# A change to a kernel

A Trainium2 kernel in raw Bass. Each change is traced through the code before it is run; then its result is given, and at the end why.

## The inputs

From the reference program:

~~~python
kernel_name = 'mk_gnn_preln_d2_gnn_r8_1e8d78'
~~~

The reference program's inputs, by name, type and shape:

~~~text
x: float32 [3750, 256]
src: int32 [120000]
dst: int32 [120000]
edge_type_8: int32 [120000]
L0_gnn_conv_weights: float32 [8, 4, 256, 64]
L0_gnn_attn_l: float32 [8, 4, 64]
L0_gnn_attn_r: float32 [8, 4, 64]
L0_gnn_h_bias: float32 [256]
L1_gnn_basis: float32 [4, 256, 256]
L1_gnn_comp: float32 [8, 4]
L1_gnn_loop_w: float32 [256, 256]
L1_gnn_h_bias: float32 [256]
L1_gnn_ln_gamma: float32 [256]
L1_gnn_ln_beta: float32 [256]
~~~

## The kernel

This version passes the check below. Parts that the changes do not touch are left out, as marked.

~~~python
from contextlib import ExitStack
import concourse.bass as bass
import numpy as np
from concourse import mybir
N, E, D, NREL, NH, HD = 3750, 120000, 256, 8, 4, 64
NB = 30
TAIL = N - (NB - 1) * 128
PAIRS = (E + NB * 255) // 256
CH = 2 * PAIRS
G = 32
KT = -(-CH // 128)
PAD = KT * 128 - CH
# ... lines 13 to 18 left out
ENT = 2 * NB + 3
# ... lines 20 to 34 left out
CUTS = 15
# ... lines 36 to 40 left out
AX = mybir.AxisListType.X
VE, SE, SYE = mybir.EngineType.DVE, mybir.EngineType.Activation, mybir.EngineType.SP
def program(nc, x, src, dst, et, w0, al, ar, hb0, basis, comp, loopw, hb1, gam, bet, out):
# ... lines 44 to 58 left out
    with ctx:
# ... lines 60 to 65 left out
        X = sb("X", [128, NB, D])
# ... lines 67 to 98 left out
        IDX = sb("IDX", [128, 130])
        before, ident, after = IDX[:, 0:128], IDX[:, 1:129], IDX[:, 2:130]
# ... lines 101 to 131 left out
        kid = sb("kid", [128, KT])
# ... lines 133 to 148 left out
        bkc = sb("bkc", [128, KT])
        blc = sb("blc", [128, KT])
# ... lines 151 to 159 left out
        t61 = E61[:, 0:KT * ENT].rearrange("p (t e) -> p t e", e=ENT)
        end61, base61, rank61, blk61 = (E61[:, KT * ENT + ENT * i:KT * ENT + ENT * i + ENT] for i in range(4))
        off1 = sb("off1", [128, KT])
        offi1 = sb("offi1", [128, KT], I32)
        lo1 = sb("lo1", [128, KT])
# ... lines 165 to 200 left out
        PB = [ctx.enter_context(nc.psum_tensor(f"PB{i}", [128, 512], F32)) for i in range(8)]
# ... lines 202 to 204 left out
        def sort_if_needed(e):
# ... lines 206 to 224 left out
            def piece(i, second):
                link, done = chain(q_c[second], i * (28 if second else 26))
                e.dma_start(di, dst[bass.ds(i * ER, ER)].rearrange("(p o) -> p o", o=1)).then_inc(q_l[second], 16)
                e.dma_start(dr, dst[bass.ds(i * ER, ER)].rearrange("(o q) -> o q", o=1).to_broadcast([ER, ER]))\
# ... lines 229 to 257 left out
            with e.If(e.value_load(flag[0:1, 0:1], min_val=0, max_val=E) > 0):
# ... lines 259 to 279 left out
                e.dma_start(eq[:, 0:ER], rtot.rearrange("(o q) -> o q", o=1).to_broadcast([ER, ER])).then_inc(q_0, 16)
# ... lines 281 to 290 left out
        s_zero, s_const, s_ve, s_sd, s_nm = (sem(f"s_{n}") for n in ("zero", "const", "ve", "sd", "nm"))
        s_wm, s_wh, s_wx, s_fm, s_fr = (sem(f"s_{n}") for n in ("wm", "wh", "wx", "fm", "fr"))
        s_h, s_tr, s_hm, s_hi, s_lo = (sem(f"s_{n}") for n in ("h", "tr", "hm", "hi", "lo"))
        s_mm, s_e0, s_ev, s_tl = (sem(f"s_{n}") for n in ("mm", "e0", "ev", "tl"))
        s_key, s_pad, s_minus, s_cn, s_cs, s_flag = (sem(f"s_{n}") for n in ("key", "pad", "minus", "cn", "cs", "flag"))
        s_off, s_bkc, s_bt, s_blk, s_loc, s_pt, s_kt = (sem(f"s_{n}") for n in ("off", "bkc", "bt", "blk", "loc", "pt", "kt"))
        s_m, s_w1p, s_er, s_dp, s_nx, s_mt, s_mr = (sem(f"s_{n}") for n in ("m", "w1p", "er", "dp", "nx", "mt", "mr"))
        s_sc, s_ty, s_es, s_oh, s_pick, s_eg = (sem(f"s_{n}") for n in ("sc", "ty", "es", "oh", "pick", "eg"))
        s_e2, s_et, s_pk, s_row, s_cf, s_cc = (sem(f"s_{n}") for n in ("e2", "et", "pk", "row", "cf", "cc"))
        s_z, s_fx, s_mx, s_zr, s_xr, s_wt, s_fm1, s_ff, s_ef = (
            sem(f"s_{n}") for n in ("z", "fx", "mx", "zr", "xr", "wt", "fm1", "ff", "ef"))
        s_sr, s_pair, s_add, s_acc, s_o1, s_ge, s_pl = (
            sem(f"s_{n}") for n in ("sr", "pair", "add", "acc", "o1", "ge", "pl"))
        s_sg = sem("s_sg")
        o_dve, o_act, o_pool = (sem(f"o_{n}") for n in ("dve", "act", "pool"))
        d_x = [sem(f"d_x{i}") for i in range(6)]
        d_e = [sem(f"d_e{i}") for i in range(4)]
        d_w = [sem(f"d_w{i}") for i in range(4)]
        d_a = [sem(f"d_a{i}") for i in range(2)]
        d_m = sem("d_m")
        d_b = sem("d_b")
        d_key = sem("d_key")
        s_prm, s_xn, s_ht, s_own = (sem(f"s_{n}") for n in ("prm", "xn", "ht", "own"))
        d_xb, d_xn = ([sem(f"d_{n}{i}") for i in range(2)] for n in ("xb", "xn"))
        d_st = [sem(f"d_st{j}") for j in range(4)]
        d_back, d_hb = sem("d_back"), sem("d_hb")
        d_el = sem("d_el")
        d_w1 = sem("d_w1s")
        d_off = sem("d_off")
        d_dlt, d_qd, d_mk = (sem(f"d_{n}") for n in ("dlt", "qd", "mk"))
        d_tab = [sem(f"d_tab{i}") for i in range(2)]
        d_gm, d_gq = sem("d_gm"), sem("d_gq")
        d_dlb = [sem(f"d_dlb{i}") for i in range(2)]
        d_typ = sem("d_typ")
        d_ty = [sem(f"d_ty{i}") for i in range(2)]
        d_fe = [[sem(f"d_fe{i}{j}") for j in range(4)] for i in range(2)]
        d_wj = sem("d_wj")
        d_out = sem("d_out")
        d_rows = sem("d_rows")
# ... lines 330 to 339 stand in the diff
        def norm_of(b):
            return next(i for i, (a, c) in enumerate(NORMS) if b < c) + 1
        def hx_of(b, i):
            return HXA[:, i, b, :] if b < ND else HX[:, i, b % 2, :]
        def product_no(b, j):
            if b < ND:
                return 4 * b + j + 1 if j < 4 else 4 * ND + b + 1
            return 5 * b + j + 1
        def reuses_hx(b):
            return b >= ND + 2
        def pair_no(g, q):
            return (GROUPS[g][0] - PAD) // 2 + q
        def units_before(k):
            return sum(a < k for a, n in UNITS)
        def units_of(g):
            k0, n = GROUPS1[g]
            return range(units_before(k0), units_before(k0 + n))
        def quarters(g):
            return -(-GROUPS[g][1] // 8)
        def batch_no(g, c):
            return sum(quarters(i) for i in range(g)) + c // 8
        def halves(g):
            return 2 if GROUPS[g][1] > 4 else 1
        def scored(g, half):
            return sum(halves(i) for i in range(g)) + half + 1
        def all_scored(g):
            return scored(g, halves(g) - 1)
        def mask_loads(g):
            return 1 if GROUPS[g][1] == G else 4
        def added_in_turn(g):
            return 0 if GROUPS[g][1] <= 8 else 9 if g == NG - 1 else 4
        def cuts(g):
            return (6, 10, 14) if g == NG - 1 else (5, 8, 11)
        def landed(layer, g, k):
# ... lines 374 to 434 left out
        def _(sp):
# ... lines 436 to 443 left out
            for a, t in enumerate((al, ar)):
                sp.dma_start(ALR[a], t.rearrange("(o r) h d -> o (r h d)", o=1).to_broadcast([128, 2048])).then_inc(d_a[a], 16)
# ... lines 446 to 510 left out
            def load_targets(g):
                k0, n = GROUPS[g]
                sp.dma_start(DLB[:, g % 2, 0:n, :].rearrange("p k e -> p (k e)"),
                             dlt[k0:k0 + n, :].rearrange("(o k) e -> o (k e)", o=1).to_broadcast([128, n * 128])
                             ).then_inc(d_dlb[g % 2], 16)
            def load_types(g):
                k0, n = GROUPS[g]
                a = -(-n // 8)
                sp.dma_start(TY[0:32 * a, g % 2, 0:128 * n // a],
                             typ[k0:k0 + n, :].rearrange("(a k) e -> a (k e)", a=a).unsqueeze(1).to_broadcast([a, 32, 128 * n // a])
# ... lines 521 to 527 left out
            def load_steps(g):
                k0, n = GROUPS[g]
                sp.dma_start(QQ[0:4 * n, 1:128],
                             qd[k0:k0 + n, :].unsqueeze(0).to_broadcast([4, n, 127])).then_inc(d_gq, 16)
# ... lines 532 to 566 left out
            sp.dma_start(HB0[:, :], hb0.rearrange("(o n) -> o n", o=1).to_broadcast([128, D])).then_inc(d_hb, 16)
# ... lines 568 to 588 left out
            for i, t in ((2, gam), (3, bet)):
                sp.dma_start(rows[:, i, :], t.rearrange("(o n) -> o n", o=1).to_broadcast([128, D])).then_inc(d_rows, 16)
# ... lines 591 to 612 left out
        def _(pool):
# ... lines 614 to 628 left out
            pool.iota(kid[:, :], [[128, KT]], base=0, channel_multiplier=1,
                      allow_small_or_imprecise_dtypes=True).then_inc(*o.of())
            pool.wait_ge(*o.last())
            pool.affine_select(out=ident[:, :], in_=ident[:, :], compare_op=ALU.not_equal, fill=1.0,
# ... lines 633 to 639 left out
            pool.dma_start(cmp_[:, :], comp.rearrange("(o r) b -> o (r b)", o=1).to_broadcast([128, 32])).then_inc(d_m, 16)
# ... lines 641 to 712 left out
            pool.tensor_tensor(TD[:, :, :], TD[:, :, :], lo1[:, :].unsqueeze(2).to_broadcast([128, KT, 128]),
# ... lines 714 to 722 left out
        def _(dv):
# ... lines 724 to 727 left out
            dv.tensor_copy(idb[:, :], ident[:, :]).then_inc(*o.of())
            dv.tensor_copy(pid[:, 0:1], kid[:, 0:1]).then_inc(*o.of())
# ... lines 730 to 737 left out
            def norm_scale(a, b, no):
                dv.wait_ge(*o.last())
                dv.tensor_scalar(ve[:, a:b], mv[:, a:b, 1], 1e-5, None, ALU.add).then_inc(*o.of(s_ve))
                dv.wait_ge(s_sd, no)
                dv.reciprocal(rs[:, a:b], sd[:, a:b]).then_inc(*o.of())
                dv.wait_ge(*o.last())
                dv.scalar_tensor_tensor(nmr[:, a:b], mv[:, a:b, 0], -1.0, rs[:, a:b], ALU.mult,
                                        ALU.mult).then_inc(*o.of(s_nm))
# ... lines 746 to 751 left out
            def first_norm(i):
                a, b = NORMS[i]
                for k in range(a, b):
                    first_stats(k)
                norm_scale(a, b, i + 1)
# ... lines 757 to 763 left out
            def remainder(b):
                s = b % 2
                t = PB[6 + s][:, 0:256]
                dv.wait_ge(s_tr, b + 1)
                if b > 1:
                    dv.wait_ge(s_hi, b - 1)
                dv.wait_ge(*o.last(2))
                dv.tensor_scalar(H0[:, s, :].bitcast(I32), t.bitcast(I32), UPPER, None,
                                 ALU.bitwise_and).then_inc(*o.of(s_hm))
                if reuses_hx(b):
                    dv.wait_ge(s_mm, product_no(b - 2, 4))
                dv.wait_ge(*o.last())
                dv.tensor_tensor(hx_of(b, 1), t, H0[:, s, :], ALU.subtract).then_inc(*o.of(s_lo))
            def fold(i):
# ... lines 778 to 781 left out
                dv.tensor_reduce(wel[:, c, w:w + 16], PRD[:, n].rearrange("p (n d) -> p n d", d=HD), AX,
# ... lines 783 to 787 left out
                    dv.wait_ge(d_tab[s], stores(b))
                dv.wait_ge(*o.last(2))
                if b >= ND:
                    dv.tensor_copy(STF[:, s, 0:CW], PB[0][:, 0:CW]).then_inc(*o.of(s_e0))
                else:
                    dv.tensor_copy(ST[:, s, 0:2, 0:D], PB[0][:, :].rearrange("p (r f) -> p r f", r=2)).then_inc(*o.of(s_e0))
            def units_first():
                def on(ins):
                    ins.then_inc(*o.of())
                    dv.wait_ge(*o.last())
                def over_chunks(t):
                    return t.unsqueeze(1).to_broadcast([128, KT, ENT])
                ones_, twos = slice(1, NB + 1), slice(NB + 2, 2 * NB + 2)
                dv.wait_ge(*o.last())
                on(dv.tensor_scalar(nbf[:, :], rct[:, :], 127.0, None, ALU.add))
                on(dv.tensor_copy(nbi[:, :], nbf[:, :]))
                on(dv.tensor_scalar(nbi[:, :], nbi[:, :], 7, None, ALU.arith_shift_right))
                on(dv.tensor_copy(nch[:, :], nbi[:, :]))
                on(dv.tensor_scalar(nbi[:, :], nbi[:, :], 1, 1, ALU.arith_shift_right, ALU.logical_shift_left))
                on(dv.tensor_copy(nbf[:, :], nbi[:, :]))
                on(dv.tensor_tensor_scan(inc[:, :], nbf[:, :], zer[:, :], 0.0, ALU.add, ALU.add))
                on(dv.tensor_tensor(bse[:, :], inc[:, :], nbf[:, :], ALU.subtract))
                on(dv.tensor_scalar(inc[:, :], inc[:, :], float(TWOS), None, ALU.min))
                on(dv.tensor_scalar(bse[:, :], bse[:, :], float(TWOS), None, ALU.min))
                on(dv.tensor_scalar(end61[:, twos], inc[:, :], float(G), None, ALU.add))
                on(dv.tensor_tensor(nbf[:, :], inc[:, :], bse[:, :], ALU.subtract))
                on(dv.tensor_scalar(bse[:, :], bse[:, :], float(G), None, ALU.add))
                on(dv.scalar_tensor_tensor(base61[:, twos], bse[:, :], -128.0, rst[:, :], ALU.mult, ALU.add))
                yield
                on(dv.tensor_tensor(nch[:, :], nch[:, :], nbf[:, :], ALU.subtract))
                on(dv.tensor_tensor_scan(end61[:, ones_], nch[:, :], zer[:, :], float(UNITS[0][0]), ALU.add, ALU.add))
                on(dv.tensor_tensor(inc[:, :], end61[:, ones_], nch[:, :], ALU.subtract))
                on(dv.tensor_tensor(inc[:, :], nbf[:, :], inc[:, :], ALU.subtract))
                on(dv.scalar_tensor_tensor(base61[:, ones_], inc[:, :], 128.0, rst[:, :], ALU.mult, ALU.add))
# ... lines 822 to 835 stand in the diff
                on(dv.tensor_reduce(off1[:, :], t61, AX, ALU.add))
                yield
                localize()
                yield
                types_of_edges()
                yield
                move_tiles(0)
                on(dv.scalar_tensor_tensor(off1[:, :], kid[:, :], 128.0, off1[:, :], ALU.mult, ALU.add))
                on(dv.tensor_scalar(off1[:, :], off1[:, :], float(E), None, ALU.min))
                on(dv.tensor_copy(offi1[:, :], off1[:, :]))
                on(dv.tensor_tensor(t61, over_chunks(iob[:, 0:ENT]), of_chunk, ALU.is_equal))
                on(dv.tensor_tensor(t61, t61, over_chunks(rank61), ALU.mult))
                yield
                move_tiles(1)
                dv.tensor_reduce(bkc[:, :], t61, AX, ALU.add).then_inc(*o.of(s_bkc))
                dv.wait_ge(*o.last())
                on(dv.tensor_tensor(t61, over_chunks(iob[:, 0:ENT]), of_chunk, ALU.is_equal))
                on(dv.tensor_tensor(t61, t61, over_chunks(blk61), ALU.mult))
                yield
                move_tiles(2)
                on(dv.tensor_reduce(lo1[:, :], t61, AX, ALU.add))
                on(dv.tensor_scalar(lo1[:, :], lo1[:, :], 128.0, None, ALU.mult))
                dv.tensor_scalar(nbi[:, :], prm[:, :], 128.0, None, ALU.mult).then_inc(*o.of(s_prm))
                yield
                move_tiles(3)
                yield
                dv.wait_ge(s_bt, 2)
                dv.wait_ge(*o.last())
                on(dv.tensor_scalar(unit_at[:, 0:64], PB[5][0:KT, 384:512:2], float(ROW0), None, ALU.mult))
                on(dv.tensor_scalar(unit_at[:, 64:64 + G], PB[5][0:KT, 384:384 + G], float(ROW0), None, ALU.mult))
            def localize():
                dv.wait_ge(d_off, 16 * 2 * KT)
                dv.wait_ge(*o.last(2))
                dv.tensor_tensor(TL[:, :, :], TD[:, :, :], lo[:, :].unsqueeze(2).to_broadcast([128, KT, 128]),
# ... lines 870 to 885 left out
            def ranks():
                def on(ins):
                    ins.then_inc(*o.of())
                    dv.wait_ge(*o.last())
                def over_ranks(t):
                    return t[:, 0:NB - 1].unsqueeze(1).to_broadcast([128, NB - 1, NB - 1])
                def down(t):
                    return t[:, 0:NB - 1].unsqueeze(2).to_broadcast([128, NB - 1, NB - 1])
# ... lines 894 to 898 left out
                on(dv.tensor_reduce(nch[:, 0:NB - 1], gt29, AX, ALU.add))
                yield
                on(dv.tensor_tensor(is29, over_ranks(nch), down(io30), ALU.is_equal))
                on(dv.tensor_tensor(gt29, is29, over_ranks(inc), ALU.mult))
                on(dv.tensor_reduce(nbf[:, 0:NB - 1], gt29, AX, ALU.add))
                yield
                on(dv.tensor_tensor(gt29, is29, over_ranks(stt), ALU.mult))
                on(dv.tensor_reduce(rst[:, 0:NB - 1], gt29, AX, ALU.add))
# ... lines 907 to 914 left out
                yield
            def edge_counts():
# ... lines 917 to 922 left out
                dv.tensor_copy(i, kid[:, :]).then_inc(*o.of())
# ... lines 924 to 933 left out
                yield
# ... lines 935 to 944 left out
                yield
                for b in range(SIGNS, NB):
# ... lines 947 to 949 left out
                    if b + 1 < NB:
                        yield
# ... lines 952 to 954 left out
                dv.scalar_tensor_tensor(TN[:, 0:EC - 1], JN[:, 0:EC - 1], 0.0, JN[:, 1:EC], ALU.add, ALU.is_gt,
                                        accum_out=cnp[0:ER, 30:31]).then_inc(*o.of())
                dv.wait_ge(*o.last())
                dv.tensor_tensor(cnp[0:ER, 31:32], JN[:, EC - 1:EC], nxt[:, :], ALU.is_gt).then_inc(*o.of(s_cn))
                yield
                dv.wait_ge(s_cs, 1)
                dv.tensor_copy(stt[:, 0:NB], PB[5][:, 256:256 + NB]).then_inc(*o.of())
                dv.wait_ge(*o.last())
                dv.tensor_scalar(stt[:, 1:SIGNS], stt[:, 1:SIGNS], 0.5, E / 2.0, ALU.mult, ALU.add).then_inc(*o.of())
                dv.wait_ge(*o.last())
                dv.memset(stt[:, NB:NB + 1], float(E)).then_inc(*o.of())
                dv.tensor_reduce(vio[:, :], PB[5][0:1, 286:288], AX, ALU.add).then_inc(*o.of())
                dv.wait_ge(*o.last())
                dv.tensor_copy(flag[:, :], vio[:, :]).then_inc(*o.of(s_flag))
                yield from ranks()
                dv.wait_ge(*o.last())
                dv.tensor_scalar(nbf[:, :], rct[:, :], 255.0, None, ALU.add).then_inc(*o.of())
                dv.wait_ge(*o.last())
                dv.tensor_copy(nbi[:, :], nbf[:, :]).then_inc(*o.of())
                dv.wait_ge(*o.last())
                dv.tensor_scalar(nbi[:, :], nbi[:, :], 8, 1, ALU.arith_shift_right, ALU.logical_shift_left).then_inc(*o.of())
                dv.wait_ge(*o.last())
                dv.tensor_copy(nch[:, :], nbi[:, :]).then_inc(*o.of())
                dv.wait_ge(*o.last())
                dv.tensor_tensor_scan(inc[:, :], nch[:, :], zer[:, :], float(PAD), ALU.add, ALU.add).then_inc(*o.of())
                dv.wait_ge(*o.last())
                dv.tensor_tensor(bse[:, :], inc[:, :], nch[:, :], ALU.subtract).then_inc(*o.of())
                dv.wait_ge(*o.last())
                dv.scalar_tensor_tensor(bse[:, :], bse[:, :], -128.0, rst[:, :], ALU.mult, ALU.add).then_inc(*o.of())
                kb = kid[:, :].unsqueeze(2).to_broadcast([128, KT, NB])
                def over_chunks(t):
                    return t[:, :].unsqueeze(1).to_broadcast([128, KT, NB])
                dv.wait_ge(*o.last())
# ... lines 988 to 1003 stand in the diff
                dv.tensor_scalar(lo[:, :], kid[:, :], float(PAD), FAR, ALU.is_lt, ALU.mult).then_inc(*o.of())
                dv.wait_ge(*o.last())
                dv.tensor_tensor(off[:, :], off[:, :], lo[:, :], ALU.add).then_inc(*o.of())
                dv.wait_ge(*o.last())
                dv.tensor_scalar(off[:, :], off[:, :], float(E), None, ALU.min).then_inc(*o.of())
                dv.wait_ge(*o.last())
                dv.tensor_copy(offi[:, :], off[:, :]).then_inc(*o.of(s_off))
                dv.wait_ge(*o.last())
                dv.tensor_reduce(blc[:, :], u830, AX, ALU.add).then_inc(*o.of())
                dv.wait_ge(*o.last())
                dv.tensor_scalar(lo[:, :], blc[:, :], 128.0, None, ALU.mult).then_inc(*o.of())
                dv.wait_ge(*o.last())
                dv.tensor_scalar(bkc[:, :], bk[:, :], float(NB - 1), None, ALU.min).then_inc(*o.of(s_bkc))
                yield
                dv.wait_ge(s_bt, 1)
                dv.tensor_copy(bkt[:, :], PB[5][0:KT, 256:384]).then_inc(*o.of())
                dv.wait_ge(*o.last())
                dv.tensor_scalar(b260[:, :], bkt[:, 0:128:2], float(ROW0), None, ALU.mult).then_inc(*o.of())
                dv.wait_ge(*o.last())
                dv.tensor_scalar(b32[:, :], PB[5][0:KT, 384:512:2], 32.0, None, ALU.mult).then_inc(*o.of(s_blk))
                yield from units_first()
            def masks():
                df, dl = MB[:, 0, :], MB[:, 1, :]
                dp, cn = PB[5][:, 256:256 + KT], PB[5][:, 264:264 + KT]
                ga, gb, mf, mb, co, gr = (MA[:, i, :] for i in range(6))
                dv.wait_ge(*o.last())
                dv.tensor_copy(df, TD[:, :, 0]).then_inc(*o.of())
                dv.wait_ge(*o.last())
                dv.tensor_copy(dl, TD[:, :, 127]).then_inc(*o.of(s_m))
                q = TK[:, :, 0:127]
                dv.wait_ge(*o.last())
                dv.tensor_tensor(q, TD[:, :, 0:127], TD[:, :, 1:128], ALU.subtract).then_inc(*o.of())
                dv.wait_ge(*o.last())
# ... lines 1037 to 1044 left out
                dv.wait_ge(*o.last())
                dv.tensor_tensor(ga, gr, MC[:, 0, :], ALU.mult).then_inc(*o.of())
                dv.wait_ge(s_nx, 1)
                dv.wait_ge(*o.last())
                dv.tensor_tensor(gb, dl, cn, ALU.mult).then_inc(*o.of())
                dv.wait_ge(*o.last())
                dv.tensor_tensor(gb, gb, MC[:, 1, :], ALU.mult).then_inc(*o.of())
                dv.wait_ge(*o.last())
                dv.tensor_scalar(MA[:, 0:2, :], MA[:, 0:2, :], 1.0, CUT, ALU.subtract, ALU.mult).then_inc(*o.of())
                dv.wait_ge(*o.last())
                dv.tensor_scalar(gr, gr, 1.0, CUT, ALU.subtract, ALU.mult).then_inc(*o.of())
                dv.wait_ge(*o.last())
                dv.tensor_scalar(mf, co, 1.0, CUT, ALU.subtract, ALU.mult).then_inc(*o.of())
                dv.wait_ge(*o.last())
                dv.tensor_scalar(mb, cn, 1.0, CUT, ALU.subtract, ALU.mult).then_inc(*o.of(s_m))
                dv.wait_ge(s_mt, 1)
                dv.tensor_copy(MR, PB[5][0:48, 384:512].rearrange("p (g k) -> p g k", g=4).unsqueeze(2)
                               .to_broadcast([48, 4, 4, G])).then_inc(*o.of(s_mr))
            def last_columns(b):
                s = b % 2
                dv.wait_ge(s_mm, product_no(b, 4))
                dv.wait_ge(*o.last(2))
                p, n = PB[4 + (b < ND and b % 2)], 32 if b < ND else NREL * ROW0 - 4 * CW
                dv.tensor_copy(ELB[:, b, :] if b < ND else STF[:, s, 4 * CW:NREL * ROW0], p[:, 0:n]).then_inc(*o.of())
                dv.tensor_copy(ERB[:, 32 * b:32 * b + 32], p[:, n:n + 32]).then_inc(*o.of(s_tl))
            def weights(j):
                n = slice(512 * j, 512 * j + 512)
                dv.wait_ge(d_w[j], 16)
                for c in range(2):
                    i = 2 * j + c
                    if j > 1:
                        dv.wait_ge(s_wh, i - 3)
                    split(two(W0[:, c, n]), features(WX[:, c, :], j), two(MT[:, 512 * (i % 4):512 * (i % 4) + 512]))
            first_norm(0)
# ... lines 1079 to 1086 stand in the diff
                if b < EASED:
                    first_columns(b)
                if 0 < b < NB - 1:
# ... lines 1090 to 1095 stand in the diff
                if b == 3:
                    dv.wait_ge(s_wh, 8)
                    split(flat(wel[:, :, :]), flat(wex[:, :, :]), MT[:, 0:128])
                    up = MT[:, 0:128].rearrange("p (c n) -> p c n", c=2)
                    dv.tensor_tensor(heads(WX), wel[:, :, 0:32].rearrange("p c (r h) -> p c r h", h=4),
                                     up[:, :, 0:32].rearrange("p c (r h) -> p c r h", h=4), ALU.subtract).then_inc(*o.of(s_wx))
                    dv.tensor_tensor(WX[:, :, NREL * ROW0:WIDE], wel[:, :, 32:64], up[:, :, 32:64], ALU.subtract).then_inc(*o.of(s_wx))
                if ND <= b < EASED:
                    last_columns(b)
                elif b == ND - 1:
# ... lines 1106 to 1116 stand in the diff
                pass
            masks()
            dv.wait_ge(s_tl, NB)
            for i in range(3):
                dv.wait_ge(*o.last())
                dv.tensor_copy(ER3[:, i, :], ERB).then_inc(*o.of(s_er if i == 2 else None))
                if i < 2:
                    dv.wait_ge(*o.last())
                    dv.tensor_tensor(ERB, ERB, ER3[:, i, :], ALU.subtract).then_inc(*o.of())
            dv.wait_ge(s_mm, 5 * NB)
            dv.wait_ge(s_hi, NB)
            dv.wait_ge(s_w1p, 2)
            dv.wait_ge(*o.last())
            dv.memset(ACC[:, :], 0.0).then_inc(*o.of(s_acc))
            places = {}
            def load_places(g):
                k0, n = GROUPS[g]
                at = nc.values_load_multi_w_load_instructions(
                    b260[k0 // 128:k0 // 128 + 1, k0 % 128 // 2:(k0 % 128 + n) // 2], engines=[VE],
                    min_val=0, max_val=(NB - 1) * ROW0, skip_runtime_bounds_check_because=
                    "the number of the block is clamped to NB - 1 on the chip")[1]
                for i, v in enumerate(at):
                    places[pair_no(g, i)] = v
            def load_units(units):
                k0, n = UNITS[units[0]]
                a = k0 % 128 // 2 if n == 2 else 64 + k0
                at = nc.values_load_multi_w_load_instructions(
                    unit_at[k0 // 128:k0 // 128 + 1, a:a + len(units)], engines=[VE],
                    min_val=0, max_val=(NB - 1) * ROW0, skip_runtime_bounds_check_because=
                    "the number of the block comes from a table of 0 to NB - 1 on the chip")[1]
                for u, v in zip(units, at):
                    places[u] = v
            def add(i, width, done):
                a = ACC[:, bass.ds(places[i], width)]
# ... lines 1151 to 1161 left out
            def onehot0(g, c):
# ... lines 1163 to 1166 left out
                dv.tensor_tensor(OH[:, 0, c:c + w, :], DL[:, k0 + c:k0 + c + w].unsqueeze(2).to_broadcast([128, w, 128]),
                                 (iob[:, :] if c and g == NG - 1 else lanes).unsqueeze(1).to_broadcast([128, w, 128]), ALU.is_equal).then_inc(*o.of(s_oh))
            def scale_rows(g, c):
# ... lines 1170 to 1174 left out
                dv.tensor_tensor(f, f, weights.unsqueeze(3).to_broadcast([128, w, 4, HD]),
                                 ALU.mult).then_inc(*o.of(s_sr))
            def attend(g):
# ... lines 1178 to 1195 left out
                yield
# ... lines 1197 to 1205 left out
                yield
# ... lines 1207 to 1236 left out
                yield
# ... lines 1238 to 1250 left out
                yield
# ... lines 1252 to 1257 left out
            def rescale(g):
# ... lines 1259 to 1262 left out
                dv.tensor_tensor(a, a, F4[:, :].unsqueeze(2).to_broadcast([128, 4, HD]), ALU.mult).then_inc(*o.of())
                dv.wait_ge(*o.last(2))
                dv.tensor_tensor(den, den, F4[:, :], ALU.mult).then_inc(*o.of())
            def finish(r):
# ... lines 1267 to 1274 left out
                dv.tensor_tensor(sums.rearrange("p (h d) -> p h d", h=4), a,
                                 rc4[:, s, :].unsqueeze(2).to_broadcast([128, 4, HD]), ALU.mult).then_inc(*o.of())
# ... lines 1277 to 1287 left out
                norm_scale(r, r + 1, FIN + r)
# ... lines 1289 to 1341 left out
            def onehot(g):
# ... lines 1343 to 1345 left out
                dv.tensor_tensor(OH[:, g % 2, 0:n, :], DL[:, k0:k0 + n].unsqueeze(2).to_broadcast([128, n, 128]),
                                 lanes.unsqueeze(1).to_broadcast([128, n, 128]), ALU.is_equal).then_inc(*o.of(s_o1))
# ... lines 1348 to 1377 left out
            for g in range(len(GROUPS1)):
# ... lines 1379 to 1389 left out
                for i, (a, b, ready, at, then) in enumerate(ENDS):
                    if g == then:
                        scaled(a, b, FIN + NB + i)
                    if g == at:
                        stats(a, b)
            for i, (a, b, ready, at, then) in enumerate(ENDS):
                if at is None:
                    stats(a, b)
                if then is None:
                    scaled(a, b, FIN + NB + i)
        @block.scalar
        def _(ac):
            o = Order(o_act)
            def root(a, b, no):
                ac.wait_ge(s_ve, no)
                ac.activation(sd[:, a:b], ve[:, a:b], ACT.Sqrt).then_inc(*o.of(s_sd))
            def relu(b):
                ac.wait_ge(s_nm, norm_of(b))
                if b > 1:
                    ac.wait_ge(s_tr, b - 1)
                ac.activation(H[:, b % 2, :], X[:, b, :], ACT.Relu, bias=nmr[:, b:b + 1],
                              scale=rs[:, b:b + 1]).then_inc(*o.of(s_h))
            def upper(b):
                ac.wait_ge(s_hm, b + 1)
                if reuses_hx(b):
                    ac.wait_ge(s_mm, product_no(b - 2, 4))
                ac.activation(hx_of(b, 0), H0[:, b % 2, :], ACT.Copy).then_inc(*o.of(s_hi))
            def columns(b, j):
                s = b % 2
                ac.wait_ge(s_mm, product_no(b, j))
                if b > 1:
                    ac.wait_ge(d_tab[s], stores(b))
                if b >= ND:
                    ac.activation(STF[:, s, CW * j:CW * j + CW], PB[j][:, 0:CW], ACT.Copy).then_inc(*o.of(s_ev))
                else:
                    ac.activation(ST[:, s, 2 * j:2 * j + 2, 0:D], PB[j][:, :].rearrange("p (r f) -> p r f", r=2),
                                  ACT.Copy).then_inc(*o.of(s_ev))
            root(0, 2, 1)
            for b in range(2):
                relu(b)
            for j in range(4):
                n = slice(512 * j, 512 * j + 512)
                for c in range(2):
                    i = 2 * j + c
                    ac.wait_ge(s_wm, i + 1)
                    ac.activation(features(WH[:, c, :], j), two(MT[:, 512 * (i % 4):512 * (i % 4) + 512]), ACT.Copy).then_inc(*o.of(s_wh))
                if j in (0, 2):
                    upper(j // 2)
            def outer_columns(b, j):
                s = b % 2
                ac.wait_ge(s_mm, product_no(b, j))
                if j == 0:
                    ac.wait_ge(d_tab[s], stores(b))
                    ac.activation(STF[:, s, 0:CW], PB[0][:, 0:CW], ACT.Copy).then_inc(*o.of(s_e0))
                    return
                n = NREL * ROW0 - 4 * CW
                ac.activation(STF[:, s, 4 * CW:NREL * ROW0], PB[4][:, 0:n], ACT.Copy).then_inc(*o.of())
                ac.activation(ERB[:, 32 * b:32 * b + 32], PB[4][:, n:n + 32], ACT.Copy).then_inc(*o.of(s_tl))
            for b in range(NB):
                if b >= EASED:
                    outer_columns(b, 0)
                columns(b, 1)
                if b and b + 1 < NB:
                    upper(b + 1)
                columns(b, 2)
                columns(b, 3)
# ... lines 1456 to 1462 stand in the diff
                    up = MT[:, 0:128].rearrange("p (c n) -> p c n", c=2)
                    ac.activation(heads(WH), up[:, :, 0:32].rearrange("p c (r h) -> p c r h", h=4), ACT.Copy).then_inc(*o.of(s_wh))
# ... lines 1465 to 1472 stand in the diff
                        ac.wait_ge(s_key, 3)
                    for k in (1 + 2 * (b - ND), 2 + 2 * (b - ND)):
                        ac.wait_ge(*o.last(2))
                        ac.activation(OHZ[0:ER, 4800 + EC * (1 - k % 2):5760 + EC * (1 - k % 2)], JN, ACT.Sign, bias=inc[0:ER, k:k + 1], scale=-1.0,
                                      accum_out=cnp[0:ER, k:k + 1]).then_inc(*o.of(s_sg if k == SIGNS - 1 else None))
            def turned(g):
                d = DLB[:, g % 2, 0:GROUPS[g][1], :].rearrange("p k e -> p (k e)")
                ac.wait_ge(d_dlb[g % 2], 16 * (g // 2 + 1))
                ac.activation(d, d, ACT.Abs, bias=kid[:, 0:1], scale=-1.0).then_inc(*o.of())
                ac.wait_ge(*o.last())
                ac.activation(d, d, ACT.Relu, bias=ones[:, 0:1], scale=-1.0).then_inc(*o.of())
            def stage(g):
                k0, n = GROUPS[g]
                at = nc.values_load_multi_w_load_instructions(
                    b32[k0 // 128:k0 // 128 + 1, k0 % 128 // 2:(k0 % 128 + n) // 2], engines=[SE],
                    min_val=0, max_val=(NB - 1) * 32, skip_runtime_bounds_check_because=
                    "the number of the block is clamped to NB - 1 on the chip")[1]
                if g:
                    ac.wait_ge(s_sc, all_scored(g - 1))
                for q in range(n // 2):
                    ac.activation(ERG[:, q, :].rearrange("p (i r) -> p i r", i=3), ER3[:, :, bass.ds(at[q], 32)],
                                  ACT.Copy).then_inc(*o.of(s_eg if q == n // 2 - 1 else None))
            def move_quarter(r, j):
                ac.wait_ge(s_mm, product_of(r, j))
                if r:
                    ac.wait_ge(d_st[j], 16 * r)
                ac.activation(ST1[:, j, :], quarter_bank(j)[:, :], ACT.Copy).then_inc(*o.of(s_ev))
            def move_own(r):
                ac.wait_ge(s_mm, product_of(r, 4))
                ac.activation(ACC[:, ROW0 * r:ROW0 * r + D], PB[2][:, 0:D], ACT.Copy).then_inc(*o.of(s_own))
            def normed(r):
                root(r, r + 1, FIN + r)
                ac.wait_ge(s_nm, FIN + r)
# ... lines 1506 to 1565 left out
            for i, (first, end, ready, at, then) in enumerate(ENDS):
# ... lines 1567 to 1570 left out
                root(first, end, FIN + NB + i)
        @block.tensor
        def _(pe):
            def flip(b):
                pe.wait_ge(s_h, b + 1)
                if b > 1:
                    pe.wait_ge(s_lo, b - 1)
                to = PB[6 + b % 2]
                pe.transpose(to[:, 0:128], H[:, b % 2, 0:128], ident[:, :])
                pe.transpose(to[:, 128:256], H[:, b % 2, 128:256], ident[:, :]).then_inc(s_tr, 1)
            def product(upper, lower, to, parts):
                for i, hx in enumerate((upper, lower)):
# ... lines 1583 to 1595 left out
                    pe.wait_ge(s_hi, b + 1)
                    pe.wait_ge(s_lo, b + 1)
                if b and j == 0:
                    pe.wait_ge(s_e0, b)
                elif j == 4:
                    pe.wait_ge(s_tl, b)
                elif b:
                    pe.wait_ge(s_ev, 3 * (b - 1) + j)
                if b < ND:
                    n, parts = 512, [lambda c, w=w: features(w[:, c, :], j) for w in (WH, WX)]
                else:
                    n = min(CW, WIDE - CW * j)
                    parts = [lambda c, w=w: w[:, c, CW * j:CW * j + n] for w in (WH, WX)]
                product(hx_of(b, 0), hx_of(b, 1), PB[j][:, 0:n], parts)
            def rest(b):
                if b == 0:
                    pe.wait_ge(s_wh, 9)
                    pe.wait_ge(s_wx, 9)
                else:
                    pe.wait_ge(s_tl, b - 1)
                product(hx_of(b, 0), hx_of(b, 1), PB[4 + b % 2][:, 0:64], [lambda c, w=w: w[:, c, :] for w in (weh, wex)])
            pair = 0
            def weigh(g, k, n, width, slot):
                nonlocal pair
                if 4 <= pair < NPAIR:
                    pe.wait_ge(s_add, pair - 3)
                if pair >= NPAIR + 5:
                    pe.wait_ge(s_add, pair - 4)
                p = bank(pair)[:, 0:width]
                for i in range(n):
                    rows_ = rows1(g, k + i) if width == D else rows0(g)[:, k + i, :]
                    last = pe.matmul(p, OH[:, slot, k + i, :], rows_, start=(i == 0), stop=(i == n - 1))
                last.then_inc(s_pair, 1)
# ... lines 1629 to 1639 stand in the diff
                    columns(b, 4)
                elif b == ND - 1:
                    for k in range(ND):
                        rest(k)
                if b == CUTS:
# ... lines 1645 to 1654 stand in the diff
                    pe.wait_ge(d_off, 16 * 2 * KT)
                    if v:
                        pe.wait_ge(s_kt, v)
                    else:
                        pe.wait_ge(s_blk, 1)
                    for i in range(2):
                        pe.transpose(PB[5][:, 128 * i:128 * i + 128], TL[:, 2 * v + i, :], ident[:, :])
                    for i in range(2):
                        last = pe.transpose(PB[5][:, 256 + 128 * i:384 + 128 * i], TK[:, 2 * v + i, :], ident[:, :])
                    last.then_inc(s_pt, 1)
                if b == NB - 1:
                    pe.wait_ge(s_bkc, 2)
                    pe.wait_ge(s_kt, VISITS)
                    pe.transpose(PB[5][0:KT, 384:512], bkc[:, :], ident[:, :]).then_inc(s_bt, 1)
            def scores(g, half):
                k0, n = GROUPS[g]
                moved_out = finished_in(g - 1)
                if half == 0:
                    pe.wait_ge(s_eg, g + 1)
                    if moved_out > 1:
                        pe.wait_ge(s_own, moved_out - 1)
                    if g == 0:
                        pe.wait_ge(s_ev, 3 * NB)
                        pe.wait_ge(s_tl, NB)
                elif moved_out > 0:
                    pe.wait_ge(s_ht, moved_out)
                for m in (2 * half, 2 * half + 1):
                    for a in range(-(-n // 8)):
                        q = 4 * a + m
                        if q >= n // 2:
                            continue
                        for i in range(3):
                            last = pe.matmul(PB[2 + half][32 * a:32 * a + 32, 256 * (m % 2):256 * (m % 2) + 256],
                                             ERG[:, q, 32 * i:32 * i + 32],
# ... lines 1689 to 1709 left out
            def flip_block(r):
# ... lines 1711 to 1715 left out
                pe.transpose(PB[3][:, 0:128], H0[:, 1, 0:128], ident[:, :])
                pe.transpose(PB[3][:, 128:256], H0[:, 1, 128:256], ident[:, :]).then_inc(s_tr, 1)
            def block_products(r):
# ... lines 1719 to 1733 left out
                for c in range(2):
                    last = pe.matmul(PB[2][:, 128 * c:128 * c + 128], HT[:, c, :], ident[:, :], start=False, stop=(c == 1))
# ... lines 1736 to 1742 left out
            pe.matmul(PB[5][:, 256:256 + KT], ident[0:1, :], no, start=False, stop=True).then_inc(s_dp, 1)
# ... lines 1744 to 1746 left out
            pe.matmul(PB[5][:, 264:264 + KT], ident[0:1, :], none, start=False, stop=True).then_inc(s_nx, 1)
            pe.wait_ge(s_m, 4)
            pe.transpose(PB[5][0:48, 384:512], MA[:, :, :].rearrange("p i t -> p (i t)"), ident[:, :]).then_inc(s_mt, 1)
# ... lines 1750 to 1753 left out
            for g in range(NG):
# ... lines 1755 to 1757 left out
                pe.transpose(PB[4][0:R, 0:128], E2[:, 0:R], ident[:, :]).then_inc(s_et, 1)
                late(g - 1, 4, cuts(g)[0])
                pe.wait_ge(s_pk, g + 1)
                pe.transpose(PB[5][0:1, 0:R], PK[0:R, 0:1], ident[0:R, 0:R])
                pe.transpose(PB[5][0:1, 128:128 + R], PK[0:R, 1:2], ident[0:R, 0:R]).then_inc(s_row, 1)
# ... lines 1763 to 1768 left out
                pe.transpose(PB[5][:, 256:256 + R], EX[0:R, :], ident[0:R, 0:R]).then_inc(s_wt, 1)
# ... lines 1770 to 1791 left out
            for i in range(4):
                for t in range(4):
                    tile = TD[:, 4 * i + t, :] if i < 2 else ERM[:, 512 * (i - 2) + 128 * t:512 * (i - 2) + 128 * t + 128]
                    last = pe.transpose(PB[2 + i][:, 128 * t:128 * t + 128], tile, ident[:, :])
# ... lines 1796 to 1827 left out
~~~

## The check

Each version is built for the chip and then run in the instruction-level simulator with its race detector on. The run must end, and the outputs must be finite and agree with the reference within bounds. A version can fail by a data race, a semaphore race, a deadlock, NaN or inf, wrong values, a read of memory that it has not written, or a refusal by the build. The simulator fills memory that was never written with NaN and refuses most reads of bytes that still belong to an earlier tile.

## Change 1, to the kernel above

~~~diff
--- before.py
+++ after.py
@@ -330,10 +330,10 @@
         NG = len(GROUPS)
         full = (NB - 1) * 128
         XS = ((0, 2), (2, 6), (6, 14), (14, 22), (22, NB - 1))
-        NORMS = [(0, 2), (2, 6)] + [(a, a + 3) for a in range(6, NB, 3)]
+        NORMS = [(0, 2), (2, 3), (3, 6)] + [(a, a + 3) for a in range(6, NB, 3)]
         NPAIR = CH // 2
         NUNIT = len(UNITS)
-        FIN = 11
+        FIN = len(NORMS)
         VISITS = KT // 2
         def x_of(k):
             return next((i for i, (a, b) in enumerate(XS) if k < b), len(XS))
@@ -822,14 +822,13 @@
                 for i, end in ((0, UNITS[0][0]), (NB + 1, G), (ENT - 1, FAR)):
                     on(dv.memset(end61[:, i:i + 1], float(end)))
                     on(dv.memset(base61[:, i:i + 1], FAR))
+                on(dv.tensor_tensor(t61, over_chunks(end61), kid[:, :].unsqueeze(2).to_broadcast([128, KT, ENT]), ALU.is_le))
+                on(dv.tensor_reduce(lo1[:, :], t61, AX, ALU.add))
                 yield
                 for t, of in ((rank61, io30), (blk61, prm)):
                     on(dv.memset(t[:, :], NB - 1.0))
                     on(dv.tensor_copy(t[:, ones_], of[:, :]))
                     on(dv.tensor_copy(t[:, twos], of[:, :]))
-                on(dv.tensor_tensor(t61, over_chunks(end61), kid[:, :].unsqueeze(2).to_broadcast([128, KT, ENT]), ALU.is_le))
-                on(dv.tensor_reduce(lo1[:, :], t61, AX, ALU.add))
-                yield
                 of_chunk = lo1[:, :].unsqueeze(2).to_broadcast([128, KT, ENT])
                 on(dv.tensor_tensor(t61, over_chunks(iob[:, 0:ENT]), of_chunk, ALU.is_equal))
                 on(dv.tensor_tensor(t61, t61, over_chunks(base61), ALU.mult))
@@ -988,16 +987,17 @@
                 dv.tensor_tensor(t830[:, :, :], over_chunks(inc), kb, ALU.is_le).then_inc(*o.of())
                 dv.wait_ge(*o.last())
                 dv.tensor_reduce(bk[:, :], t830[:, :, :], AX, ALU.add).then_inc(*o.of())
+                yield
                 dv.wait_ge(*o.last())
                 dv.tensor_tensor(t830[:, :, :], over_chunks(io30), bk[:, :].unsqueeze(2).to_broadcast([128, KT, NB]),
                                  ALU.is_equal).then_inc(*o.of())
                 dv.wait_ge(*o.last())
                 dv.tensor_tensor(u830, t830[:, :, :], over_chunks(prm), ALU.mult).then_inc(*o.of())
-                yield
                 dv.wait_ge(*o.last())
                 dv.tensor_tensor(t830[:, :, :], t830[:, :, :], over_chunks(bse), ALU.mult).then_inc(*o.of())
                 dv.wait_ge(*o.last())
                 dv.tensor_reduce(off[:, :], t830[:, :, :], AX, ALU.add).then_inc(*o.of())
+                yield
                 dv.wait_ge(*o.last())
                 dv.scalar_tensor_tensor(off[:, :], kid[:, :], 128.0, off[:, :], ALU.mult, ALU.add).then_inc(*o.of())
                 dv.wait_ge(*o.last())
@@ -1079,8 +1079,8 @@
             weights(0)
             remainder(0)
             weights(1)
+            remainder(1)
             weights(2)
-            remainder(1)
             weights(3)
             counts = edge_counts()
             for b in range(NB):
@@ -1090,6 +1090,7 @@
                     remainder(b + 1)
                 if b == 0:
                     first_norm(1)
+                    first_norm(2)
                 if b < 4:
                     fold(2 * b)
                     fold(2 * b + 1)
@@ -1106,11 +1107,11 @@
                     for k in range(ND):
                         last_columns(k)
                 if b == 3:
-                    first_norm(2)
+                    first_norm(3)
                 elif b > 3 and b + 5 < NB:
                     first_stats(b + 5)
                 if b > 3 and b % 3 == 0 and b + 3 < NB:
-                    norm_scale(b + 3, b + 6, 3 + (b - 3) // 3)
+                    norm_scale(b + 3, b + 6, 4 + (b - 3) // 3)
                 if b >= ND - 1:
                     next(counts, None)
             for _ in counts:
@@ -1456,7 +1457,7 @@
                 if b >= EASED:
                     outer_columns(b, 4)
                 if b == 0:
-                    root(2, 6, 2)
+                    root(2, 3, 2)
                 if b == ND - 1:
                     ac.wait_ge(s_wm, 9)
                     ac.activation(weh[:, :, :].rearrange("p c n -> p (c n)"), MT[:, 0:128], ACT.Copy).then_inc(*o.of(s_wh))
@@ -1465,8 +1466,10 @@
                     ac.activation(WH[:, :, NREL * ROW0:WIDE], up[:, :, 32:64], ACT.Copy).then_inc(*o.of(s_wh))
                 if b + 2 < NB:
                     relu(b + 2)
+                if b == 0:
+                    root(3, 6, 3)
                 if b >= 3 and b % 3 == 0 and b + 3 < NB:
-                    root(b + 3, b + 6, 3 + (b - 3) // 3)
+                    root(b + 3, b + 6, 4 + (b - 3) // 3)
                 if ND <= b < ND + 10:
                     if b == ND:
                         ac.wait_ge(s_fr, 8)
@@ -1629,11 +1632,16 @@
                 pair += 1
             pe.wait_ge(s_const, 1)
             flip(0)
+            flip(1)
             for b in range(NB):
                 columns(b, 0)
                 columns(b, 1)
-                if b + 1 < NB:
+                if 0 < b < NB - 1:
                     flip(b + 1)
+                if b == CUTS + 6:
+                    pe.wait_ge(s_bkc, 1)
+                    pe.transpose(PB[5][0:KT, 256:384], bkc[:, :], ident[:, :])
+                    pe.transpose(PB[5][0:KT, 384:512], blc[:, :], ident[:, :]).then_inc(s_bt, 1)
                 columns(b, 2)
                 columns(b, 3)
                 if b >= ND:
@@ -1645,10 +1653,6 @@
                     pe.wait_ge(s_cn, 1)
                     pe.wait_ge(s_sg, 1)
                     pe.matmul(PB[5][:, 256:288], ones[0:ER, :], cnp[0:ER, 0:32], start=True, stop=True).then_inc(s_cs, 1)
-                if b == CUTS + 4:
-                    pe.wait_ge(s_bkc, 1)
-                    pe.transpose(PB[5][0:KT, 256:384], bkc[:, :], ident[:, :])
-                    pe.transpose(PB[5][0:KT, 384:512], blc[:, :], ident[:, :]).then_inc(s_bt, 1)
                 if 0 <= b - TURN < VISITS:
                     v = b - TURN
                     pe.wait_ge(s_loc, 1)
~~~

### Trace

1. The diff, in order.
 - `NORMS`: `(2, 6)` is split into `(2, 3), (3, 6)`. `FIN = 11` becomes `FIN = len(NORMS)`.
 - `units_first`: the `is_le` and the reduce into `lo1` move above a yield, and one yield goes. Touches `t61`, `end61`, `lo1`.
 - `edge_counts`: one yield becomes two, at other places. Touches `bk`, `t830`, `u830`, `off`.
 - Vector prologue: `remainder(1)` moves ahead of `weights(2)`. Touches `H0`, PB[7], `s_tr`, `s_hm`, `s_lo`.
 - Vector loop: `first_norm(2)` at b = 0, `first_norm(3)` at b = 3, later numbers one higher. Touches `ve`, `sd`, `s_ve`, `s_sd`, `s_nm`.
 - Scalar loop: `root(2, 3, 2)`, then after `relu(2)` `root(3, 6, 3)`, later numbers one higher.
 - Tensor: `flip(1)` moves before the loop, and the `s_bt` transposes move from the end of b = CUTS+4 = 19 to the middle of b = 21. Touches PB[5], `s_bkc`, `s_bt`.

2. Prologue. Can `remainder(1)` before `weights(2)` hang? It waits `s_tr >= 2`. `flip(1)` now follows `flip(0)` and waits only `s_h >= 2`; Scalar issues both relus before its weights loop. `b > 1` is false, so no `s_lo` or `s_hi` wait applies. Scalar's `upper(1)` still comes at j = 2, needing `s_hm >= 2` and `s_wm` up to 6, which Vector supplies. `weights(2)` needs `s_wh` 1 and 2 (i-3 with i = 4, 5), from Scalar's j = 0. No cycle. The transposes use PB[6] and PB[7], which are separate banks. In the loop, `0 < b < NB - 1` gives flips 2 to 29, each once; `flip(2)` waits `s_lo >= 1`.

3. Early norm numbering. At b = 0 Vector issues numbers 2 for (2,3) and 3 for (3,6), waiting `s_sd` 2 and 3. Scalar issues `root(2, 3, 2)`, then `relu(2)`, which waits `s_nm >= norm_of(2)` = 2, then `root(3, 6, 3)`. `relu(2)` needs `s_tr >= 1`, which is met. Vector's number 2 finishes without root 3, so the chain closes. `relu(3)` waits 3. At b = 3 Vector's `first_norm(3)` covers (6,9) with number 4, and Scalar's `root(6, 9, 4)` matches. At b = 6 both give (9,12) number 5. At b = 24 both give (27,30) number 4 + 7 = 11. The early numbering is consistent.

4. `units_first`. Are the operands of the moved `is_le` written by then? `end61[:, twos]`, `end61[:, ones_]` and the three memset columns 0, NB+1 and ENT-1 precede it, each through `on`, which waits for completion. The value that the moved reduce leaves in `lo1` is then only read through `of_chunk`. `rank61` and `blk61` are not its inputs, and they lie in their own slices beyond `KT * ENT`. This closes.

5. `edge_counts` yields. The arithmetic order is unchanged and every op keeps `dv.wait_ge(*o.last())`. One yield is gained before `s_bkc` and one is lost in `units_first`, so `localize` stays at its old resume. The Tensor wait for `s_bkc` goes from the end of b = 19 to after `flip(22)` in b = 21, which gives Vector more time. The exact resume needs the values of `ND` and `TURN` and the left-out yields, and those lines are left out. The printed shift, one resume later against more than one block later, shows no new cycle.

6. The finishing numbers. Does `FIN = len(NORMS)` preserve the meaning of `FIN`? Old `NORMS`: 2 + 8 (a = 6, 9, ..., 27) = 10 entries, numbers 1 to 10. `finish(0)` used `norm_scale(0, 1, FIN + 0)`, number 11, the eleventh increment of `s_ve`. The first end group was FIN + NB + 0 = 41 = 10 + 30 + 1. So the old `FIN` was the length plus one. New `NORMS`: 3 + 8 = 11 entries, using increments 1 to 11. The first finishing norm makes increment 12, yet `FIN` is 11. Every number after the block loop is one too small.

7. Scalar side at r = 0: `normed(0)` calls `root(0, 1, 11)`, whose `ac.wait_ge(s_ve, 11)` was met by the norm of blocks 27 to 29. It then reads `ve[:, 0:1]`, which Vector writes anew in `finish(0)` with increment 12. Could another wait order them? Between them `normed` has only `root` before `ac.wait_ge(s_nm, FIN + r)`. Scalar lines before that call are partly left out, but the printed handoff for this value is `s_ve` itself. At r = 15 the wait is 26, while the write makes increment 27; at r = 29 it is 40 against 41.

8. Vector side, independently. `norm_scale(0, 1, 11)` writes `ve[:, 0:1]`, then does `dv.wait_ge(s_sd, 11)`, already met by `root(27, 30, 11)`. `dv.reciprocal(rs[:, 0:1], sd[:, 0:1])` follows with nothing printed ordering it after Scalar's new Sqrt into `sd[:, 0:1]`. The two instructions sit adjacent in the shown function, so no left-out line can intervene. The Trainium skill's big-picture page says the engines run in parallel and synchronise only through semaphores. The Sqrt write and the reciprocal read of one column are therefore unordered. `s_nm >= 11` is stale too, so the normed activation may read `nmr` and `rs` while Vector writes them.

9. Is it instead a deadlock or a semaphore race? All thresholds are too low, so nothing waits for a missing increment. Each of `s_ve`, `s_sd` and `s_nm` is incremented by one engine in a fixed order, so the same increment always meets a given threshold; only the data behind it is wrong.

10. Weighing. The prologue, flips, early norms and moved reduces hold. The off-by-one in `FIN` leaves `ve`, `sd`, `rs` and `nmr` unordered between Vector and Scalar for every block's final norm, on every schedule. Stale columns could also give wrong values, but the race detector should meet the unordered access first. The forecast is a data race on the small norm tiles at the first finished block.

Verdict before the run: it fails with a data race (chance of passing: 4 in 100).

### Result

The version failed with a data race.

~~~text
RaceCondition: Single-core race (core 0)
WRITE(xb_56) without proper synchronization with prior op READ(xb_56) which is Activation instruction #361, but this WRITE is only synchronized with Activation instructions through #341.
Prior Instruction I-23105 : ACT Activation wait:S[s_nm]>=11 out=[dt.float32@H0_set+256:[[512, 128], [1, 256]]] in=[dt.float32@xb_56_set:[[512, 128], [1, 256]], dt.float32@nmr_set:[[30, 128], [1, 1]], dt.float32@rs_set:[[30, 128], [1, 1]], 0] func=ActivationFunctionType.Relu  update:S[s_h]++1
Current Instruction I-10749 : DVE TensorTensor wait:S[o_dve]>=329 out=[dt.float32@xb_56_set:[[512, 128], [1, 256]]] in=[dt.float32@xb_56_set:[[512, 128], [1, 256]], dt.float32@H0_set:[[512, 128], [1, 256]]] op=AluOpType.add  update:S[s_xn]++1
~~~

## Trying a fix

Step 6 found it, and step 8 foresaw the early activation. The prior Relu waits `s_nm` >= 11 with `nmr` and `rs` at column 0: `FIN + 0`, already met by blocks 27 to 29. It reads `xb_56` unordered against the Vector add; `FIN` must be 12.

~~~diff
--- before.py
+++ after.py
@@ -334,5 +334,5 @@
         NPAIR = CH // 2
         NUNIT = len(UNITS)
-        FIN = len(NORMS)
+        FIN = len(NORMS) + 1
         VISITS = KT // 2
         def x_of(k):
~~~

With eleven early norms, `FIN` = 12 makes the first finishing wait count the first finishing increment of `s_ve`, `s_sd` and `s_nm`; the end groups start at 42 = 11 + 30 + 1. The early handoffs already line up. Both engines use the same name, so no new mismatch is expected. The main risk is a later fault hidden so far, such as in left-out lines; the moved `s_bt` transposes and yields were already passed without a report. Chance of passing: 92 in 100.

The patched version passed the check.

The run confirms that `FIN = len(NORMS) + 1` alone removes the reported race and that no second fault showed in the simulator; the patched version was not run on a chip. It cures the fault: each finishing wait counts its own increment again. It adds no wait and gives up no part of the change. `FIN` is the one place to mend, since the printed finishing numbers of both engines derive from it. The reported add stands in left-out lines; that it comes before the twelfth increment of `s_nm`, and so before the mended Relu, is inferred from the pass.

## Why change 1 failed

The rule is that a wait for at least a count orders what follows it behind the increments it counts, not behind a later one. `NORMS` and the calls of `norm_scale` and `root` set that number. Before the change, 10 entries and a literal `FIN` of 11 made the first finishing number the first increment after the block loop.

A chip could be harmed too: the Trainium skill's big-picture page says that engines synchronise only through semaphores. The Relu could take the block before the add, with a stale scale and bias (not run).

The trace in hindsight. The forecast of a data race was right, and step 6 decided it.

Step 10 is false where it forecasts the race "on the small norm tiles": the reported pair is the Relu's read and the Vector add on `xb_56`, a tile that the trace never named. Step 8 had come closest with "`s_nm >= 11` is stale too". The `sd` and `ve` conflicts of steps 7 and 8 follow from the printed handoffs, but some lines around the calls are left out and no message shows them.

Step 5 rested on left-out values of `ND` and `TURN`. The patched version keeps those yields and the b = 21 transposes and passed, which settles that doubt for the simulator.

To carry over. When a change lengthens a list whose entries number semaphore increments, recount the first number used after the list. A constant that stands for that first number must then be the length plus one; if it is one short, each wait that uses it can be met one increment early.
